# A change to a kernel

A Trainium2 kernel in raw Bass. Each change is traced through the code before it is run; then its result is given, and at the end why.

## The inputs

The reference program's inputs, by name, type and shape:

~~~text
L0_attn_x: float32 [1, 2048, 128]
L0_attn_in_proj_w: float32 [772, 128]
L0_attn_conv_w: float32 [512, 4]
L0_attn_conv_b: float32 [512]
L0_attn_dt_bias: float32 [4]
L0_attn_A_log: float32 [4]
L0_attn_D: float32 [4]
L0_attn_norm_w: float32 [256]
L0_attn_out_proj_w: float32 [128, 256]
L0_attn_ln_w: float32 [128]
L0_attn_ln_b: float32 [128]
L0_ffn_wqkv: float32 [2, 128, 1536]
L0_ffn_q_scale: float32 [2, 64]
L0_ffn_k_scale: float32 [2, 64]
L0_ffn_wo: float32 [2, 512, 128]
L0_ffn_ln_g: float32 [2, 128]
L0_ffn_ln_b: float32 [2, 128]
L0_ffn_w1: float32 [2, 128, 682]
L0_ffn_b1: float32 [2, 682]
L0_ffn_w2: float32 [2, 341, 128]
L0_ffn_b2: float32 [2, 128]
L1_attn_w_down_q: float32 [64, 128]
L1_attn_w_down_kv: float32 [64, 128]
L1_attn_w_up_q: float32 [1024, 64]
L1_attn_w_up_k: float32 [1024, 64]
L1_attn_w_up_v: float32 [1024, 64]
L1_attn_w_out: float32 [128, 1024]
L1_attn_ln_scale: float32 [128]
L1_attn_ln_bias: float32 [128]
L1_ffn_input_ids: int32 [2, 64]
L1_ffn_gate_w: float32 [16, 128]
L1_ffn_gate_b: float32 [16]
L1_ffn_w13: float32 [16, 128, 128]
L1_ffn_w2: float32 [16, 128, 64]
L1_ffn_w13_s: float32 [128, 128]
L1_ffn_w2_s: float32 [128, 64]
~~~

## The kernel

This version passes the check below. Parts that the changes do not touch are left out, as marked.

~~~python
import concourse.bass as bass
from concourse import mybir
from concourse.alu_op_type import AluOpType as ALU
from contextlib import ExitStack
import numpy as np
F32 = mybir.dt.float32
F32R = mybir.dt.float32r
BF16 = mybir.dt.bfloat16
ACT = mybir.ActivationFunctionType
AX = mybir.AxisListType
P = 128
D = 128
S = 2048
T = S // P
CH = 512
NC = S // CH
EPS = 1e-5
class Chain:
    def __init__(self, eng, sem):
        self.eng, self.sem, self.n = eng, sem, 0
    def __call__(self, ins):
        self.n += 1
        ins.then_inc(self.sem, 1)
        self.eng.wait_ge(self.sem, self.n)
class Space:
# ... lines 26 to 33 left out
    def sb(self, name, shape, dt=F32):
        return self.stack.enter_context(self.nc.sbuf_tensor(f"{self.name}.{name}", shape, dt))
    def ps(self, name, shape, dt=F32):
        return self.stack.enter_context(self.nc.psum_tensor(f"{self.name}_{name}", shape, dt))
    def sem(self, name):
        holder = self.nc.semaphore(f"{self.name}_{name}")
        sem = holder.__enter__()
        Space.used.append((holder, sem))
        return sem
def clear_semaphores(nc):
    with nc.Block() as block:
        @block.gpsimd
        def _(pool):
            for _, sem in Space.used:
                pool.sem_clear(sem)
    while Space.used:
        Space.used.pop()[0].__exit__(None, None, None)
def normalise(nc, name, src, dst, scale=None, shift=None, residual=None):
    with Space(nc, name) as sp:
# ... lines 53 to 55 left out
        eps = sp.sb("eps", [P, 1])
        order, var_ready, std_ready = sp.sem("order"), sp.sem("var"), sp.sem("std")
        scaled, eps_ready, shifted = sp.sem("scaled"), sp.sem("eps_ready"), sp.sem("shifted")
        with nc.Block() as block:
            @block.vector
            def _(dve):
                nc.vector.memset(eps[:], EPS).then_inc(eps_ready, 1)
# ... lines 63 to 67 left out
                ins.then_inc(var_ready, 1)
                dve.wait_ge(std_ready, 1)
# ... lines 70 to 72 left out
                dve.wait_ge(var_ready, 1)
# ... lines 74 to 77 left out
                else:
                    for t in range(T):
                        nc.vector.scalar_tensor_tensor(out=dst[:, t], in0=src[:, t], scalar=moments[:, t, 0:1],
                                                       in1=scale, op0=ALU.subtract, op1=ALU.mult).then_inc(scaled, 1)
                    dve.wait_ge(shifted, 1)
# ... lines 83 to 86 left out
            if scale is not None:
                @block.gpsimd
                def _(pool):
                    nc.gpsimd.tensor_tensor(residual[:], residual[:], shift.unsqueeze(1).broadcast_to([P, T, D]),
                                            ALU.add).then_inc(shifted, 1)
            @block.scalar
            def _(act):
                act.wait_ge(eps_ready, 1)
                act.wait_ge(var_ready, 1)
                nc.scalar.activation(spread[:], moments[:, :, 1], ACT.Sqrt,
                                     bias=eps[:, 0:1]).then_inc(std_ready, 1)
# ... lines 98 to 100 left out
def state_space(nc, dram, const, x_tok, out_tok):
    ident, upto, after, ones = const["ident"], const["upto"], const["after"], const["ones"]
    HP = HEADS_S * P
    with Space(nc, "ss") as sp:
# ... lines 105 to 115 left out
        w_loaded = sp.sem("w_loaded")
        dt_bias, a_log, skip = rows[:, 0:4], rows[:, 4:8], rows[:, 8:12]
        ln_w, ln_b = rows[:, 12:12 + D], rows[:, 12 + D:12 + 2 * D]
        with Space(nc, "ssa") as sa:
# ... lines 120 to 124 left out
            turn_done, xT_ready, pads = sa.sem("turn_done"), sa.sem("xT_ready"), sa.sem("pads")
            proj_done, raw_ready, conv_done = sa.sem("proj_done"), sa.sem("raw_ready"), sa.sem("conv_done")
            zdt_done, z_read, order = sa.sem("zdt_done"), sa.sem("z_read"), sa.sem("order")
            with nc.Block() as block:
                @block.sync
                def _(sync):
                    for dst, src in ((w_xbc, "w_xbc"), (w_zdt, "w_zdt"), (conv_w, "conv_w"), (conv_b, "conv_b"),
                                     (rows, "ss_rows"), (norm_w, "norm_w"), (w_out, "w_out_s")):
                        sync.dma_start(dst[:], dram[src]).then_inc(w_loaded, 16)
                @block.gpsimd
                def _(pool):
                    nc.gpsimd.memset(raw[:, :, 0:TAPS - 1], 0.0).then_inc(pads, 1)
                @block.tensor
                def _(pe):
                    pe.wait_ge(const["x_loaded"], 16)
                    pe.wait_ge(const["loaded"], const["count"])
# ... lines 141 to 163 left out
                def _(act):
# ... lines 165 to 171 left out
                    for ct in range(4):
# ... lines 173 to 179 left out
                        for c in range(NC):
                            n = ct * NC + c
                            act.wait_ge(proj_done, n + 1)
                            nc.scalar.activation(raw[:, ct % 2, TAPS - 1 + c * CH:TAPS - 1 + (c + 1) * CH],
                                                 proj[:, n % 4], ACT.Copy).then_inc(raw_ready, 1)
# ... lines 185 to 188 left out
                def _(dve):
                    link = Chain(dve, order)
                    dve.wait_ge(pads, 1)
                    dve.wait_ge(w_loaded, 7 * 16)
                    for ct in range(4):
                        dve.wait_ge(raw_ready, NC * (ct + 1))
                        link(nc.vector.tensor_scalar(xbc[:, ct], raw[:, ct % 2, 0:S], conv_w[:, ct, 0:1], None,
                                                     ALU.mult))
                        for k in range(1, TAPS):
                            ins = nc.vector.scalar_tensor_tensor(out=xbc[:, ct], in0=raw[:, ct % 2, k:k + S],
                                                                 scalar=conv_w[:, ct, k:k + 1], in1=xbc[:, ct],
                                                                 op0=ALU.mult, op1=ALU.add)
                            if k < TAPS - 1:
                                link(ins)
                        ins.then_inc(conv_done, 1)
# ... lines 204 to 207 left out
        with Space(nc, "ssb") as sb_:
            size = sb_.sb("size", [P, T, HEADS_S])
            top = sb_.sb("top", [P, T, HEADS_S])
# ... lines 211 to 215 left out
            d_v, d_a, order, sums_done, grown = (sb_.sem("d_v"), sb_.sem("d_a"), sb_.sem("order"),
                                                 sb_.sem("sums_done"), sb_.sem("grown"))
            with nc.Block() as block:
                @block.vector
                def _(dve):
# ... lines 221 to 236 left out
                    nc.vector.tensor_scalar(decay[:], decay[:], -1.0, DECAY_MIN, ALU.mult, ALU.max).then_inc(d_v, 1)
# ... lines 238 to 243 left out
                def _(act):
                    nc.scalar.activation(a_exp[:], a_log, ACT.Exp).then_inc(d_a, 1)
                    act.wait_ge(d_v, 1)
                    nc.scalar.activation(e[:], size[:], ACT.Exp, scale=-1.0).then_inc(d_a, 1)
                    act.wait_ge(d_v, 2)
                    nc.scalar.activation(lu[:], u[:], ACT.Ln).then_inc(d_a, 1)
                    act.wait_ge(sums_done, 1)
                    nc.scalar.activation(grow[:], sums[:, 0:3 * HT].rearrange("p (k n) -> p k n", k=3), ACT.Exp)\
                        .then_inc(grown, 1)
                @block.tensor
                def _(pe):
                    pe.wait_ge(d_v, 3)
                    flat = decay[:].rearrange("p t h -> p (t h)")
                    for k, mask in enumerate((upto, after, ones)):
                        ins = nc.tensor.matmul(sums[:, k * HT:(k + 1) * HT], mask[:], flat, start=True, stop=True)
                    ins.then_inc(sums_done, 1)
# ... lines 260 to 263 left out
        with Space(nc, "ssc") as sc:
# ... lines 265 to 281 left out
            m = {n: sc.sem(n) for n in names}
            h4 = "p (h q) -> p h q"
            with nc.Block() as block:
# ... lines 285 to 317 left out
                def _(pool):
                    def steps_of(c):
                        if c >= 2:
                            pool.wait_ge(m["front"], c - 1)
                        nc.gpsimd.tensor_tensor(steps[:, c % 2].rearrange(h4, h=HEADS_S),
                                                upto[:].unsqueeze(1).broadcast_to([P, HEADS_S, P]),
                                                per_head(decay[:, c], P), ALU.mult).then_inc(m["steps_ready"], 1)
# ... lines 325 to 339 left out
                def _(act):
                    for c in range(T):
                        act.wait_ge(m["front"], c + 1)
                        if c >= 2:
                            act.wait_ge(m["st_done"], c - 1)
                            act.wait_ge(m["x_ready"], c - 1)
                        nc.scalar.activation(xb[:, c % 2], turned[:, c % 2, 0:3 * P], ACT.Copy)\
                            .then_inc(m["xb_ready"], 1)
                        if c >= 2:
                            act.wait_ge(m["mix_ready"], c - 1)
                        nc.scalar.activation(fade[:, c % 2], between[:, c % 2], ACT.Exp).then_inc(m["fade_ready"], 1)
                @block.vector
                def _(dve):
# ... lines 353 to 366 left out
                    for c in range(T):
# ... lines 368 to 377 left out
                        nc.vector.tensor_tensor(nxt, nxt, st_ps[:, 0:INNER], ALU.add).then_inc(m["state_ready"], 1)
# ... lines 379 to 383 left out
                        nc.vector.tensor_tensor(y[:], y[:], y_ps[:, c % 2, 0:INNER], ALU.add).then_inc(m["y_read"], 1)
                        dve.wait_ge(m["y_read"], c + 1)
                        link(nc.vector.tensor_tensor(y[:], y[:], x_sk[:, c % 2], ALU.add))
                        nc.vector.tensor_tensor(gate[:, c], gate[:, c], y[:], ALU.mult).then_inc(m["gated"], 1)
        with Space(nc, "ssd") as sd:
# ... lines 389 to 392 left out
            eps = sd.sb("eps", [P, 1])
            turned = sd.ps("turned", [P, 2, CH])
            prod = sd.ps("prod", [P, 2, CH])
            m = {n: sd.sem(n) for n in ("turn_done", "yT_ready", "prod_done", "out_ready", "total_ready", "rms_ready",
                                        "order", "eps_ready", "sq")}
            with nc.Block() as block:
                @block.tensor
                def _(pe):
                    def turn(t):
                        if t >= 2:
                            pe.wait_ge(m["yT_ready"], t - 1)
                        for k in range(2):
                            ins = nc.tensor.transpose(turned[:, t % 2, k * P:(k + 1) * P], gate[:, t, k * P:(k + 1) * P],
                                                      ident[:])
                        ins.then_inc(m["turn_done"], 1)
                    turn(0)
                    for t in range(T):
                        if t + 1 < T:
                            turn(t + 1)
# ... lines 412 to 414 left out
                        for k in range(2):
                            ins = nc.tensor.matmul(prod[:, t % 2, 0:D], yT[:, t % 2, k * P:(k + 1) * P], w_out[:, k],
# ... lines 417 to 419 left out
                def _(act):
# ... lines 421 to 427 left out
                    nc.scalar.activation(rms[:], total[:], ACT.Sqrt, bias=eps[:, 0:1], scale=1.0 / INNER)\
                        .then_inc(m["total_ready"], 1)
                    for t in range(T):
# ... lines 431 to 433 left out
                        nc.scalar.activation(yT[:, t % 2], turned[:, t % 2, 0:INNER], ACT.Copy)\
                            .then_inc(m["yT_ready"], 1)
                @block.vector
                def _(dve):
                    nc.vector.memset(eps[:], EPS).then_inc(m["eps_ready"], 1)
                    dve.wait_ge(m["total_ready"], 1)
                    nc.vector.reciprocal(rms[:], rms[:]).then_inc(m["rms_ready"], 1)
                    dve.wait_ge(m["rms_ready"], 1)
                    for t in range(T):
                        dve.wait_ge(m["prod_done"], t + 1)
                        nc.vector.scalar_tensor_tensor(out=out_tok[:, t], in0=prod[:, t % 2, 0:D],
                                                       scalar=rms[:, t:t + 1], in1=x_tok[:, t], op0=ALU.mult,
                                                       op1=ALU.add).then_inc(m["out_ready"], 1)
        normalise(nc, "ssn", out_tok, out_tok, ln_w, ln_b, x_tok)
    normalise(nc, "n0", out_tok, out_tok)
    clear_semaphores(nc)
DEPTH = 2
HEADS_L, HEAD_L, WINDOW = 8, 64, 64
INNER_L = HEADS_L * HEAD_L
PAIRS = HEADS_L // 2
KEYS = WINDOW + P
HIDDEN = 341
HID_T = 3
NORM_MIN = 1e-12
MASKED = -1e30
def attention_layer(nc, dram, const, tables, layer, src, dst):
    with Space(nc, f"la{layer}") as sp:
        wqkv = sp.sb("wqkv", [P, 3 * INNER_L])
        wrot = sp.sb("wrot", [P, 2 * INNER_L])
        scales = sp.sb("scales", [P, 4])
        wo = sp.sb("wo", [P, PAIRS, D])
        qkT = sp.sb("qkT", [P, 2 * PAIRS, S])
        loaded = sp.sem("loaded")
# ... lines 467 to 473 stand in the diff
    N = F * NC
    LAG = F + 3
    LIFT = 2.0 ** 20
    with Space(nc, f"lp{layer}") as s:
        hT = s.sb("hT", [P, S + 1])
        square = s.sb("square", [P, 2, CH])
        rotated = s.sb("rotated", [P, 2, CH])
        turned_by = s.sb("turned_by", [P, 2, CH])
        norms = s.sb("norms", [64, S])
        parts = s.sb("parts", [64, S], F32R)
        unit = s.sb("unit", [64, 1])
        shared = s.ps("shared", [P, 2, CH])
        plain = s.ps("plain", [P, 2, CH])
        swapped = s.ps("swapped", [P, 2, CH])
        sums = s.ps("sums", [P, 1, CH])
        v_ps = s.ps("v_ps", [P, 1, CH])
        m = {n: s.sem(n) for n in ("turn_done", "low_ready", "high_ready", "zeroed", "proj_done", "square_ready",
                                   "cos_done", "sin_done", "rot_ready", "sums_done", "norms_ready", "v_done",
                                   "v_read", "unit_set", "ln_ready", "inv_ready", "coarse_ready", "parts_ready",
                                   "spread_done", "scaled")}
        def cols(c):
            return slice(c * CH, (c + 1) * CH)
        with nc.Block() as block:
            @block.sync
            def _(sync):
                for d, n in ((wqkv, f"wqkv{layer}"), (wrot, f"wrot{layer}"), (scales, f"scales{layer}"),
                             (wo, f"wo{layer}")):
                    sync.dma_start(d[:], dram[n]).then_inc(loaded, 16)
            @block.tensor
            def _(pe):
                for g in range(NC):
# ... lines 505 to 507 left out
                    for k in range(4):
                        ins = nc.tensor.transpose(shared[:, g % 2, k * P:(k + 1) * P], src[:, 4 * g + k], ident[:])
                    ins.then_inc(m["turn_done"], 1)
                pe.wait_ge(loaded, 4 * 16)
                pe.wait_ge(tables["loaded"], tables["count"])
                pe.wait_ge(m["zeroed"], 1)
                def sum_squares(n):
                    c, f = divmod(n, F)
# ... lines 516 to 520 left out
                def spread(n):
                    c, f = divmod(n, F)
# ... lines 523 to 527 left out
                for n in range(N + LAG):
                    c, f = divmod(n, F)
# ... lines 530 to 552 left out
            def _(act):
                for g in range(NC):
                    act.wait_ge(m["turn_done"], g + 1)
                    nc.scalar.activation(hT[0:64, cols(g)], shared[0:64, g % 2], ACT.Copy).then_inc(m["low_ready"], 1)
# ... lines 557 to 564 left out
                for n in range(N + 1):
                    if n < N:
# ... lines 567 to 571 left out
                        if n % 2:
                            t = n // 2
                            act.wait_ge(m["v_done"], t + 1)
                            nc.scalar.activation(v[:, t], v_ps[:, 0], ACT.Copy).then_inc(m["v_read"], 1)
# ... lines 576 to 578 left out
            def _(dve):
# ... lines 580 to 592 left out
                for n in range(N + LAG):
# ... lines 594 to 613 left out
                    if n >= LAG:
# ... lines 615 to 619 left out
                        nc.vector.tensor_tensor(q, q, shared[:, w % 2], ALU.mult).then_inc(m["scaled"], 1)
            @block.gpsimd
            def _(pool):
                for n in range(N):
                    c, f = divmod(n, F)
                    pool.wait_ge(m["cos_done"], n + 1)
                    pool.wait_ge(m["sin_done"], n + 1)
                    nc.gpsimd.tensor_tensor(qkT[:, f, cols(c)], rotated[:, n % 2], turned_by[:, n % 2], ALU.add)\
                        .then_inc(m["rot_ready"], 1)
def attend_local(nc, const, layer, band, qkT, v, wo, src, dst):
    ident = const["ident"]
# ... lines 631 to 634 left out
    with Space(nc, f"lt{layer}") as s:
        probs = s.sb("probs", [P, 2, HH, W])
        before = s.sb("before", [P, 2, HH * P])
# ... lines 638 to 645 left out
        prod = s.ps("prod", [P, CH])
        names = ["zeroed", "sim_done", "max_ready", "bias_ready", "exp_done", "recip_ready", "probs_ready",
                 "turn_done", "own_ready", "before_ready", "o_done", "oT_ready", "prod_done", "added"]
        m = {n: s.sem(n) for n in names}
        def first_key(u):
            return WINDOW if u < 2 else 0
        with nc.Block() as block:
            @block.tensor
            def _(pe):
                def front(u):
                    t, half = divmod(u, 2)
                    lo = first_key(u)
                    if u >= 2:
                        pe.wait_ge(m["exp_done"], u - 1)
                    for b in range(2):
                        bank = sim[:, u % 2, b]
# ... lines 662 to 670 left out
                def turn(u):
                    pe.wait_ge(m["probs_ready"], u + 1)
                    if u >= 1:
                        pe.wait_ge(m["own_ready"], u)
                        pe.wait_ge(m["before_ready"], u)
                    for h in range(HH):
                        nc.tensor.transpose(before_ps[:, h * P:(h + 1) * P], probs[:, u % 2, h, 0:P], ident[:])
                        ins = nc.tensor.transpose(own_ps[:, h * P:(h + 1) * P], probs[:, u % 2, h, P:], ident[:])
                    ins.then_inc(m["turn_done"], 1)
                def values(u):
                    t, half = divmod(u, 2)
# ... lines 682 to 697 left out
                def output(t):
# ... lines 699 to 701 left out
                    for k in range(PAIRS):
                        ins = nc.tensor.matmul(prod[:, 0:D], qkT[:, k, t * P:(t + 1) * P], wo[:, k], start=(k == 0),
# ... lines 704 to 706 left out
                for u in range(U + 3):
# ... lines 708 to 713 left out
                    if u < U:
                        turn(u)
            @block.scalar
            def _(act):
                act.wait_ge(m["zeroed"], 1)
                def exps(u):
                    lo = first_key(u)
                    act.wait_ge(m["bias_ready"], u + 1)
                    for b in range(2):
                        for k in range(2):
                            slot = 2 * b + k
                            ins = nc.scalar.activation(probs[:, u % 2, slot, WINDOW + lo:],
                                                       sim[:, u % 2, b, k * KEYS + lo:(k + 1) * KEYS], ACT.Exp,
# ... lines 727 to 730 left out
                for u in range(U + 1):
                    if u >= 1:
# ... lines 733 to 735 left out
                        nc.scalar.activation(own[:, (u - 1) % 2], own_ps[:], ACT.Copy).then_inc(m["own_ready"], 1)
                    if u + 1 < U:
                        exps(u + 1)
                    if u >= 1:
                        t, half = divmod(u - 1, 2)
                        act.wait_ge(m["o_done"], u)
                        nc.scalar.activation(qkT[:, 2 * half:2 * half + 2, t * P:(t + 1) * P],
                                             oT_ps[:, 0:2 * P].rearrange("p (k n) -> p k n", k=2), ACT.Copy)\
                            .then_inc(m["oT_ready"], 1)
            @block.vector
            def _(dve):
                nc.vector.memset(probs[:], 0.0).then_inc(m["zeroed"], 1)
                def biases(u):
                    dve.wait_ge(m["sim_done"], u + 1)
                    lo = first_key(u)
                    scores = sim[:, u % 2, :, 0:2 * KEYS].rearrange("p b (k n) -> p b k n", k=2)[:, :, :, lo:]
# ... lines 752 to 754 left out
                    nc.vector.tensor_scalar(bias[:, u % 2], most[:, u % 2], -SCALE, None, ALU.mult)\
                        .then_inc(m["bias_ready"], 1)
                def divide(u):
                    dve.wait_ge(m["exp_done"], u + 1)
                    nc.vector.reciprocal(total[:, u % 2], total[:, u % 2]).then_inc(m["recip_ready"], 1)
                    dve.wait_ge(m["recip_ready"], u + 1)
                    p = probs[:, u % 2, :, WINDOW:]
                    nc.vector.tensor_tensor(p, p, total[:, u % 2].unsqueeze(2).broadcast_to([P, HH, KEYS]),
                                            ALU.mult).then_inc(m["probs_ready"], 1)
                biases(0)
                for u in range(U + 3):
                    if 1 <= u <= U:
                        dve.wait_ge(m["turn_done"], u)
                        if u >= 3:
                            dve.wait_ge(m["o_done"], u - 2)
                        nc.vector.tensor_copy(before[:, (u - 1) % 2], before_ps[:]).then_inc(m["before_ready"], 1)
                    if u < U:
                        divide(u)
                    if u + 1 < U:
                        biases(u + 1)
                    if u >= 3 and u % 2:
# ... lines 776 to 783 stand in the diff
        b1 = sp.sb("b1", [P, 2, HID_T])
        w2 = sp.sb("w2", [P, HID_T, D])
        b2 = sp.sb("b2", [P, D])
        norm = sp.sb("norm", [P, 2])
        hT = sp.sb("hT", [P, S])
        hidden = sp.sb("hidden", [P, HID_T, S])
        gelu = sp.sb("gelu", [P, 2, CH])
        stats = sp.sb("stats", [P, T, 6])
# ... lines 792 to 797 stand in the diff
            a_ps = s.ps("a_ps", [P, 2, CH])
            g_ps = s.ps("g_ps", [P, 2, CH])
# ... lines 800 to 839 stand in the diff
                        if n >= 2:
                            pe.wait_ge(m["hidden_ready"], n - 1)
                        hc = hT[:, c * CH:(c + 1) * CH]
                        nc.tensor.matmul(g_ps[:, n % 2], w1[:, 1, f * P:(f + 1) * P], hc, start=True, stop=True)\
                            .then_inc(m["g_done"], 1)
                        nc.tensor.matmul(a_ps[:, n % 2], w1[:, 0, f * P:(f + 1) * P], hc, start=True, stop=True)\
                            .then_inc(m["a_done"], 1)
                    def down(t):
                        pe.wait_ge(m["hidden_ready"], HID_T * (t // 4 + 1))
                        if t >= 2:
                            pe.wait_ge(m["added"], t - 1)
                        for f in range(HID_T):
# ... lines 852 to 867 stand in the diff
                        nc.scalar.activation(spread[:, tiles], moments[:, tiles, 1], ACT.Sqrt, bias=eps[:, 0:1])\
                            .then_inc(m["std_ready"], 1)
                    for n in range(NC * HID_T):
                        act.wait_ge(m["g_done"], n + 1)
                        if n >= 2:
                            act.wait_ge(m["hidden_ready"], n - 1)
                        f = n % HID_T
                        nc.scalar.activation(gelu[:, n % 2], g_ps[:, n % 2], ACT.Gelu, bias=b1[:, 1, f:f + 1])\
                            .then_inc(m["gelu_ready"], 1)
# ... lines 877 to 885 stand in the diff
                        dve.wait_ge(m["stats_ready"], g + 1)
# ... lines 887 to 896 stand in the diff
                        dve.wait_ge(m["recip_ready"], g + 1)
                        dve.wait_ge(m["var_ready"], g + 1)
                        for t in range(4 * g, 4 * g + 4):
# ... lines 900 to 933 stand in the diff
            copy32 = s.sb("copy32", [64, 2 * PAIRS, P])
            got = s.sem("got")
            with nc.Block() as block:
                @block.sync
                def _(sync):
                    for n in ("cos", "sin", "head_sum"):
# ... lines 940 to 945 stand in the diff
                    nc.vector.tensor_copy(tables["band"][:], band32[:])
                    nc.vector.tensor_copy(tables["head_copy"][:], copy32[:])
        for layer in range(DEPTH):
            attention_layer(nc, dram, const, tables, layer, x if layer == 0 else cur, cur)
            clear_semaphores(nc)
        with nc.Block() as block:
            @block.vector
            def _(dve):
                nc.vector.tensor_tensor(x[:], x[:], cur[:], ALU.add)
    normalise(nc, "n1", x, x)
HEADS_G, HEAD_G, LATENT = 16, 64, 64
PAIRS_G = HEADS_G // 2
QW = 4 * P
UNITS = HEADS_G * NC
RT = 4
QH = QW // 2
HALVES = S // QH
NEAR = 8
FAR = T - NEAR
RUN = FAR * 32
def latent_attention(nc, dram, const, x, acc):
    ident = const["ident"]
# ... lines 968 to 970 left out
    with Space(nc, "g") as sp:
# ... lines 972 to 974 left out
        waves_loaded = sp.sem("waves_loaded")
        normalise(nc, "gn", x, acc)
        with Space(nc, "ga") as s:
            norm = s.sb("norm", [P, 2])
# ... lines 979 to 986 left out
            m = {n: s.sem(n) for n in ("loaded", "turn_done", "hT_ready", "down_done", "c_ready", "v_done", "m_done",
                                       "doubled", "copied")}
            with nc.Block() as block:
                @block.sync
                def _(sync):
                    for d, n in ((norm, "g_norm"), (w_down, "w_down"), (w_v, "w_v"), (w_o, "w_o")):
                        sync.dma_start(d[:], dram[n]).then_inc(m["loaded"], 16)
                    sync.dma_start(waves[:], dram["g_waves"]).then_inc(waves_loaded, 16)
                @block.tensor
                def _(pe):
                    for g in range(NC):
                        if g >= 2:
                            pe.wait_ge(m["hT_ready"], g - 1)
                        for k in range(4):
                            ins = nc.tensor.transpose(turned[:, g % 2, k * P:(k + 1) * P], acc[:, 4 * g + k], ident[:])
                        ins.then_inc(m["turn_done"], 1)
                    pe.wait_ge(m["loaded"], 4 * 16)
# ... lines 1004 to 1013 left out
                    for k in range(2):
                        if k:
                            pe.wait_ge(m["copied"], 2)
                        for h in range(8 * k, 8 * k + 8):
                            rows = slice(h % 2 * 64, h % 2 * 64 + 64)
                            at = h // 2 % 4
                            for half in range(2):
                                ins = nc.tensor.matmul(m_ps[half * 64:half * 64 + 64, h % 2, at * P:(at + 1) * P],
# ... lines 1022 to 1024 left out
                def _(dve):
                    dve.wait_ge(m["loaded"], 4 * 16)
                    for g in range(NC):
                        dve.wait_ge(m["turn_done"], g + 1)
                        nc.vector.tensor_scalar(hT[:, g * CH:(g + 1) * CH], turned[:, g % 2], norm[:, 0:1],
                                                norm[:, 1:2], ALU.mult, ALU.add).then_inc(m["hT_ready"], 1)
                    dve.wait_ge(m["turn_done"], NC)
                    nc.vector.tensor_scalar(acc[:], x[:], 2.0, None, ALU.mult).then_inc(m["doubled"], 1)
# ... lines 1033 to 1048 left out
                def _(pool):
                    nc.gpsimd.memset(mixers[:, 0:2], 0.0)
# ... lines 1051 to 1071 left out
        m = {n: sp.sem("m_" + n) for n in
# ... lines 1073 to 1085 left out
        def send_keys(sync, turn, at, half):
            sync.wait_ge(m["low_ready"], PIECES + 2 * half + 1)
# ... lines 1088 to 1097 left out
        def load_w(sync, turn, pair):
            sync.dma_start(w_up[:, turn], dram["w_up"][bass.ds(pair, 1), :, :].rearrange("a p n -> (a p) n"))\
                .then_inc(w_loaded[turn], 16)
# ... lines 1101 to 1133 left out
            def _(pool):
                nc.gpsimd.memset(near[:], 0.0).then_inc(m["zeroed"], 1)
                for n in range(PIECES):
                    pool.wait_ge(m["first_free"], 2 * n + 2)
                    nc.gpsimd.tensor_tensor(cos_part[:, n % 2], cos_part[:, n % 2], sin_part[:, n % 2], ALU.add)\
                        .then_inc(m["roped"], 1)
                nc.gpsimd.memset(zero[:], 0.0)
                nc.gpsimd.memset(mixed[:], 0.0)
                nc.gpsimd.memset(sums[:], 1.0)
                nc.gpsimd.memset(recip[:], 1.0)
            @block.tensor
            def _(pe):
                pe.wait_ge(w_loaded[0], 16)
                for n in range(PIECES):
                    kind, c_ = n % 2, n // 2
                    for swap in range(2):
                        use = 2 * n + swap
                        if use >= 4:
                            pe.wait_ge(m["first_free"], use - 3)
                        projected(score[:, use % 4], 0, kind, swap, slice(c_ * CH, (c_ + 1) * CH))\
                            .then_inc(m["first_full"], 1)
# ... lines 1155 to 1181 left out
            def _(act):
                for n in range(PIECES):
                    kind, c_ = n % 2, n // 2
                    act.wait_ge(m["roped"], n + 1)
                    if kind == 0 and c_:
                        act.wait_ge(m["k_loaded"], 64 * c_)
                    nc.scalar.activation(first_part(n, 0), cos_part[:, n % 2], ACT.Copy)\
                        .then_inc(m["high_ready"], 1)
# ... lines 1190 to 1201 left out
        def take_piece(act, half, kind):
            act.wait_ge(m["raw_free"], 2 * half + 1 + kind)
            act.wait_ge(m["piece_full"], 2 * half + 1 + kind)
            nc.scalar.activation(raw[:, kind], side[:, kind], ACT.Copy).then_inc(m["piece_taken"], 1)
# ... lines 1206 to 1209 left out
        def copy_tiles(act, w, r, tiles):
            nc.scalar.activation(near[:, w, tiles, r * P:(r + 1) * P], turned[:].rearrange("p (t n) -> p t n", n=P),
                                 ACT.Copy).then_inc(m["near_copied"], 1)
# ... lines 1213 to 1226 left out
        def mix(pe, w, tiles):
            for t in tiles:
                half = slice(t % 2 * 64, t % 2 * 64 + 64)
# ... lines 1230 to 1238 left out
        def take_mixed(act, count):
            act.wait_ge(m["mix_done"], count)
            nc.scalar.activation(mixed[:], mix_ps[:], ACT.Copy).then_inc(m["mixed_ready"], 1)
# ... lines 1242 to 1246 left out
        def take_output(act, U):
            act.wait_ge(m["out_full"], U + 1)
            act.wait_ge(m["added"], U + 1)
            nc.scalar.activation(scaled[:], side[:, 0], ACT.Copy).then_inc(m["out_taken"], 1)
        def add_output(pool, w, chunk, U):
            a = acc[:, 4 * chunk:4 * chunk + 4].rearrange("p t d -> p (t d)")
            pool.wait_ge(m["out_taken"], U + 1)
            pool.wait_ge(m["recip_ready"], U + 1)
# ... lines 1255 to 1259 left out
            nc.gpsimd.tensor_tensor(a, a, scaled[:], ALU.add).then_inc(m["added"], 1)
        def reciprocals(dve, w, U):
# ... lines 1262 to 1265 left out
            nc.vector.reciprocal(recip[:, w], recip[:, w]).then_inc(m["recip_ready"], 1)
# ... lines 1267 to 1280 left out
        def make_parts(pool, g, j, at, half, kind):
# ... lines 1282 to 1284 left out
            pool.wait_ge(m["piece_taken"], 2 * half + 2 + kind)
# ... lines 1286 to 1288 left out
            nc.gpsimd.tensor_tensor(total, total, both[:, QH:], ALU.add).then_inc(m["order"], 1)
            pool.wait_ge(m["order"], n + 2)
            if kind == 0:
                high, low = k_part[:, 0], k_part[:, 1]
                pool.wait_ge(m["k_loaded"], 256 + 64 * half)
# ... lines 1294 to 1296 left out
            nc.gpsimd.tensor_tensor(high, total, zero[:].broadcast_to([P, QH]), ALU.add).then_inc(m["order"], 1)
            pool.wait_ge(m["order"], n + 3)
            nc.gpsimd.tensor_tensor(low, total, high.bitcast(F32), ALU.subtract).then_inc(m["low_ready"], 1)
            pool.wait_ge(m["low_ready"], PIECES + 2 * half + 1 + kind)
            pool.sem_inc(m["raw_free"], 1)
        MIXED_AT = (range(4, 8), range(8, 12), range(12, T), range(0, 4))
        with nc.Block() as block:
# ... lines 1304 to 1355 left out
            def _(pe):
# ... lines 1357 to 1360 left out
                with pe.Fori(0, PAIRS_G // 2) as i:
                    for turn in range(2):
                        g = 2 * i + turn
                        for j in range(NC):
                            for w in range(2):
                                U = 8 * g + 2 * j + w
                                for r in range(RT):
# ... lines 1368 to 1398 left out
                                    if w == 0 and r == 1:
                                        pe.wait_ge(w_loaded[1 - turn], 16 * (i + 1 + turn))
# ... lines 1401 to 1420 left out
            def _(dve):
                dve.sem_inc(m["recip_ready"], 2)
# ... lines 1423 to 1438 left out
            def _(act):
# ... lines 1440 to 1443 left out
                with act.Fori(0, PAIRS_G // 2) as i:
                    for turn in range(2):
                        g = 2 * i + turn
                        for j in range(NC):
                            for w in range(2):
                                U = 8 * g + 2 * j + w
                                H = 8 * g + 2 * j
                                for r in range(RT):
# ... lines 1452 to 1460 left out
                                    else:
# ... lines 1462 to 1464 left out
                                        act.wait_ge(m["recip_ready"], U + 3)
# ... lines 1466 to 1480 left out
EXPERTS, TOP, HID_E = 16, 4, 64
ROUTE = 2.5
GROUPS = EXPERTS // 2 + 1
def experts(nc, dram, const, x):
    ident = const["ident"]
    E = EXPERTS
    with Space(nc, "e") as sp:
# ... lines 1488 to 1494 left out
        w_loaded = sp.sem("w_loaded")
        with Space(nc, "ea") as s:
# ... lines 1497 to 1511 left out
            m = {n: s.sem(n) for n in ("loaded", "turn_done", "xT_ready", "score_done", "score_ready", "zeroed",
# ... lines 1513 to 1515 left out
                def _(sync):
                    for d, n in ((router, "router"), (rows, "router_bias"), (lower, "lower"), (copy32, "head_copy")):
                        sync.dma_start(d[:], dram[n]).then_inc(m["loaded"], 16)
                    for d, n in ((w_gate, "w_gate"), (w_up, "w_up_e"), (w_down, "w_down_e")):
                        sync.dma_start(d[:], dram[n]).then_inc(w_loaded, 16)
# ... lines 1521 to 1540 left out
                def _(act):
                    for g in range(NC):
                        act.wait_ge(m["turn_done"], g + 1)
                        nc.scalar.activation(xT[:, g * CH:(g + 1) * CH], turned[:, g % 2], ACT.Copy)\
                            .then_inc(m["xT_ready"], 1)
                    act.wait_ge(m["score_done"], 1)
                    nc.scalar.activation(score[:].rearrange("p t e -> p (t e)"), score_ps[:, 0:T * E], ACT.Sigmoid)\
                        .then_inc(m["score_ready"], 1)
                @block.gpsimd
                def _(pool):
                    nc.gpsimd.memset(comb[:], 0.0).then_inc(m["zeroed"], 1)
# ... lines 1552 to 1585 left out
        with Space(nc, "eb") as s:
            hidden = s.sb("hidden", [P, GROUPS, S])
# ... lines 1588 to 1591 left out
            prod = s.ps("prod", [P, 2, CH])
            m = {n: s.sem(n) for n in ("g_done", "u_done", "silu_ready", "mult_done", "hidden_ready", "prod_done",
                                       "added")}
            with nc.Block() as block:
# ... lines 1596 to 1624 left out
                def _(act):
                    for n in range(NC * GROUPS):
                        act.wait_ge(m["g_done"], n + 1)
                        if n >= 2:
                            act.wait_ge(m["mult_done"], n - 1)
                        nc.scalar.activation(gated[:, n % 2], g_ps[:, n % 2], ACT.Silu).then_inc(m["silu_ready"], 1)
                @block.vector
                def _(dve):
# ... lines 1633 to 1647 left out
                            dve.sem_inc(m["hidden_ready"], 1)
                    def add(t):
                        dve.wait_ge(m["prod_done"], t + 1)
                        nc.vector.tensor_tensor(x[:, t], x[:, t], prod[:, t % 2, 0:D], ALU.add).then_inc(m["added"], 1)
# ... lines 1652 to 1659 left out
def build(nc, dram, out, stages=4):
    with Space(nc, "top") as top:
        x_tok = top.sb("x_tok", [P, T, D])
        const = {n: top.sb(n, [P, P]) for n in ("ident", "upto", "after", "ones")}
        const["ident16"] = top.sb("ident16", [P, P], BF16)
        const["x_loaded"], const["loaded"] = nc.alloc_semaphore("x_loaded"), nc.alloc_semaphore("consts_loaded")
# ... lines 1666 to 1670 left out
            def _(sync):
                sync.dma_start(x_tok[:], dram["x"].rearrange("(t p) d -> p t d", p=P)).then_inc(const["x_loaded"], 16)
                for n in ("ident", "upto", "after"):
                    sync.dma_start(const[n][:], dram[n]).then_inc(const["loaded"], 16)
            @block.vector
            def _(dve):
                nc.vector.memset(const["ones"][:], 1.0)
                dve.wait_ge(const["loaded"], const["count"])
                nc.vector.tensor_copy(const["ident16"][:], const["ident"][:])
# ... lines 1680 to 1691 left out
                def _(sync):
                    sync.dma_start(out.rearrange("(t p) d -> p t d", p=P), last[:]).then_inc(stored, 16)
                    sync.wait_ge(stored, 16)
def _layout(i):
# ... lines 1696 to 1714 left out
    half = np.arange(0, HEAD_L, 2, dtype=np.float32)
# ... lines 1716 to 1774 left out
    w2 = np.concatenate([f["L1_ffn_w2"], f["L1_ffn_w2_s"][None], np.zeros((1, D, HID_E), np.float32)])
    a["w_down_e"] = w2.transpose(0, 2, 1).reshape(GROUPS, P, D).transpose(1, 0, 2)
    return {n: np.ascontiguousarray(v) for n, v in a.items()}
def kernel(**inputs):
# ... lines 1779 to 1784 left out
    dram = {n: nc.dram_tensor(n, a.shape, _mybir.dt.from_np(a.dtype), kind="ExternalInput").ap()
# ... lines 1786 to 1790 left out
~~~

## The check

Each version is built for the chip and then run in the instruction-level simulator with its race detector on. The run must end, and the outputs must be finite and agree with the reference within bounds. A version can fail by a data race, a semaphore race, a deadlock, NaN or inf, wrong values, a read of memory that it has not written, or a refusal by the build. The simulator fills memory that was never written with NaN and refuses most reads of bytes that still belong to an earlier tile.

## Change 1, to the kernel above

~~~diff
--- before.py
+++ after.py
@@ -467,7 +467,7 @@
         v = sp.sb("v", [P, T, INNER_L])
         project_qkv(nc, dram, const, tables, layer, src, wqkv, wrot, scales, wo, qkT, v, loaded)
         attend_local(nc, const, layer, tables["band"], qkT, v, wo, src, dst)
-    feed_forward(nc, dram, const, layer, dst)
+    feed_forward(nc, dram, const, tables, layer, dst)
 def project_qkv(nc, dram, const, tables, layer, src, wqkv, wrot, scales, wo, qkT, v, loaded):
     ident, head_sum, head_copy = const["ident"], tables["head_sum"], tables["head_copy"]
     F = 2 * PAIRS
@@ -776,8 +776,10 @@
                         t = (u - 3) // 2
                         dve.wait_ge(m["prod_done"], t + 1)
                         nc.vector.tensor_tensor(dst[:, t], prod[:, 0:D], src[:, t], ALU.add).then_inc(m["added"], 1)
-def feed_forward(nc, dram, const, layer, x):
-    ident = const["ident"]
+def feed_forward(nc, dram, const, tables, layer, x):
+    ident, moved = const["ident"], tables["moved"]
+    HALF = D // 2
+    GROUP = 4 * HALF
     with Space(nc, f"ff{layer}") as sp:
         h = sp.sb("h", [P, T, D])
         w1 = sp.sb("w1", [P, 2, HID_T * P])
@@ -792,6 +794,7 @@
         moments = sp.sb("moments", [P, T, 2])
         spread = sp.sb("spread", [P, T])
         eps = sp.sb("eps", [P, 1])
+        warm = sp.sb("warm", [P, 1])
         loaded = sp.sem("loaded")
         with Space(nc, f"fp{layer}") as s:
             turned = s.ps("turned", [P, 2, CH])
@@ -800,40 +803,40 @@
             prod = s.ps("prod", [P, 2, CH])
             m = {n: s.sem(n) for n in ("turn_done", "hT_ready", "a_done", "g_done", "gelu_ready", "hidden_ready",
                                        "prod_done", "added", "biased", "half_ready", "eps_set", "stats_ready",
-                                       "var_ready", "std_ready", "recip_ready", "h_ready")}
-            shifted = [s.sem(f"shifted{g}") for g in range(NC)]
+                                       "var_ready", "std_ready", "recip_ready", "h_ready", "shift_done",
+                                       "shift_taken")}
+            def shifted(g, lo=0):
+                return prod[:, g // 2, g % 2 * GROUP + lo * HALF:(g % 2 + 1) * GROUP].rearrange("p (t d) -> p t d",
+                                                                                               d=HALF)
             with nc.Block() as block:
                 @block.sync
                 def _(sync):
-                    half = slice(D // 2, D)
-                    for g in range(NC):
-                        lo, hi = 4 * g, 4 * g + 4
-                        sync.dma_start(h[1:P, lo:hi, half], x[0:P - 1, lo:hi, half]).then_inc(shifted[g], 16)
-                        first = max(lo, 1)
-                        sync.dma_start(h[0:1, first:hi, half], x[P - 1:P, first - 1:hi - 1, half])\
-                            .then_inc(shifted[g], 16)
-                    for d, n in ((w1, "w1"), (b1, "b1"), (w2, "w2"), (b2, "b2"), (norm, "ffn_norm")):
+                    for d, n in ((norm, "ffn_norm"), (w1, "w1"), (b1, "b1"), (w2, "w2"), (b2, "b2")):
                         sync.dma_start(d[:], dram[f"{n}{layer}"]).then_inc(loaded, 16)
                 @block.gpsimd
                 def _(pool):
-                    nc.gpsimd.memset(h[0:1, 0, D // 2:D], 0.0)
-                    nc.gpsimd.tensor_copy(h[:, :, 0:D // 2], x[:, :, 0:D // 2]).then_inc(m["half_ready"], 1)
+                    for g in range(NC):
+                        tiles = slice(4 * g, 4 * g + 4)
+                        nc.gpsimd.tensor_copy(h[:, tiles, 0:HALF], x[:, tiles, 0:HALF]).then_inc(m["half_ready"], 1)
                     pool.wait_ge(loaded, 5 * 16)
-                    for g in range(NC):
-                        pool.wait_ge(shifted[g], 32)
-                    pool.wait_ge(m["half_ready"], 1)
+                    pool.wait_ge(m["shift_done"], NC)
+                    pool.wait_ge(m["half_ready"], NC)
                     nc.gpsimd.tensor_tensor(x[:], x[:], b2[:].unsqueeze(1).broadcast_to([P, T, D]), ALU.add)\
                         .then_inc(m["biased"], 1)
                 @block.tensor
                 def _(pe):
-                    for g in range(NC):
+                    def shift(g):
+                        first = 1 if g == 0 else 0
+                        nc.tensor.matmul(shifted(g), moved[:, 0:P], x[:, 4 * g:4 * g + 4, HALF:], start=True, stop=False)
+                        nc.tensor.matmul(shifted(g, first), moved[:, P:], x[:, 4 * g - 1 + first:4 * g + 3, HALF:],
+                                         start=False, stop=True).then_inc(m["shift_done"], 1)
+                    def turn(g):
                         pe.wait_ge(m["h_ready"], g + 1)
                         if g >= 2:
                             pe.wait_ge(m["hT_ready"], g - 1)
                         for k in range(4):
                             ins = nc.tensor.transpose(turned[:, g % 2, k * P:(k + 1) * P], h[:, 4 * g + k], ident[:])
                         ins.then_inc(m["turn_done"], 1)
-                    pe.wait_ge(loaded, 5 * 16)
                     def up(n):
                         c, f = divmod(n, HID_T)
                         pe.wait_ge(m["hT_ready"], c + 1)
@@ -852,16 +855,32 @@
                             ins = nc.tensor.matmul(prod[:, t % 2, 0:D], hidden[:, f, t * P:(t + 1) * P], w2[:, f],
                                                    start=(f == 0), stop=(f == HID_T - 1))
                         ins.then_inc(m["prod_done"], 1)
+                    for g in range(NC):
+                        shift(g)
+                    turn(0)
+                    turn(1)
+                    pe.wait_ge(loaded, 5 * 16)
                     for c in range(NC + 1):
                         if c < NC:
                             for f in range(HID_T):
                                 up(c * HID_T + f)
+                        if c + 2 < NC:
+                            turn(c + 2)
+                        if c == 1:
+                            pe.wait_ge(m["shift_taken"], NC)
                         if c:
                             for t in range(4 * (c - 1), 4 * c):
                                 down(t)
                 @block.scalar
                 def _(act):
+                    def take(g):
+                        act.wait_ge(m["shift_done"], g + 1)
+                        nc.scalar.activation(h[:, 4 * g:4 * g + 4, HALF:], shifted(g), ACT.Copy)\
+                            .then_inc(m["shift_taken"], 1)
                     act.wait_ge(m["eps_set"], 1)
+                    nc.scalar.activation(warm[:], eps[:], ACT.Sqrt)
+                    for g in range(NC):
+                        take(g)
                     for g in range(NC):
                         tiles = slice(4 * g, 4 * g + 4)
                         act.wait_ge(m["var_ready"], g + 1)
@@ -877,9 +896,9 @@
                 @block.vector
                 def _(dve):
                     nc.vector.memset(eps[:], EPS).then_inc(m["eps_set"], 1)
-                    dve.wait_ge(m["half_ready"], 1)
                     def moments_of(g):
-                        dve.wait_ge(shifted[g], 32)
+                        dve.wait_ge(m["half_ready"], g + 1)
+                        dve.wait_ge(m["shift_taken"], g + 1)
                         for t in range(4 * g, 4 * g + 4):
                             ins = nc.vector.bn_stats(stats[:, t], h[:, t])
                         ins.then_inc(m["stats_ready"], 1)
@@ -887,10 +906,7 @@
                         for t in range(4 * g, 4 * g + 4):
                             ins = nc.vector.bn_aggr(moments[:, t], stats[:, t])
                         ins.then_inc(m["var_ready"], 1)
-                    moments_of(0)
-                    for g in range(NC):
-                        if g + 1 < NC:
-                            moments_of(g + 1)
+                    def centre(g):
                         tiles = slice(4 * g, 4 * g + 4)
                         dve.wait_ge(m["std_ready"], g + 1)
                         nc.vector.reciprocal(spread[:, tiles], spread[:, tiles]).then_inc(m["recip_ready"], 1)
@@ -900,34 +916,52 @@
                             ins = nc.vector.tensor_scalar(h[:, t], h[:, t], moments[:, t, 0:1], spread[:, t:t + 1],
                                                           ALU.subtract, ALU.mult)
                         ins.then_inc(m["h_ready"], 1)
-                    dve.wait_ge(loaded, 5 * 16)
-                    for g in range(NC):
+                    def take_turned(g):
                         dve.wait_ge(m["turn_done"], g + 1)
                         nc.vector.tensor_scalar(hT[:, g * CH:(g + 1) * CH], turned[:, g % 2], norm[:, 0:1],
                                                 norm[:, 1:2], ALU.mult, ALU.add).then_inc(m["hT_ready"], 1)
+                    def hide(n):
+                        c, f = divmod(n, HID_T)
+                        dve.wait_ge(m["gelu_ready"], n + 1)
+                        dve.wait_ge(m["a_done"], n + 1)
+                        nc.vector.scalar_tensor_tensor(out=hidden[:, f, c * CH:(c + 1) * CH], in0=a_ps[:, n % 2],
+                                                       scalar=b1[:, 0, f:f + 1], in1=gelu[:, n % 2], op0=ALU.add,
+                                                       op1=ALU.mult).then_inc(m["hidden_ready"], 1)
                     def add(t):
                         dve.wait_ge(m["prod_done"], t + 1)
                         dve.wait_ge(m["biased"], 1)
                         nc.vector.tensor_tensor(x[:, t], x[:, t], prod[:, t % 2, 0:D], ALU.add).then_inc(m["added"], 1)
-                    for c in range(NC + 1):
-                        if c < NC:
-                            for f in range(HID_T):
-                                n = c * HID_T + f
-                                dve.wait_ge(m["gelu_ready"], n + 1)
-                                dve.wait_ge(m["a_done"], n + 1)
-                                nc.vector.scalar_tensor_tensor(out=hidden[:, f, c * CH:(c + 1) * CH],
-                                                               in0=a_ps[:, n % 2], scalar=b1[:, 0, f:f + 1],
-                                                               in1=gelu[:, n % 2], op0=ALU.add, op1=ALU.mult)\
-                                    .then_inc(m["hidden_ready"], 1)
-                        if c:
-                            for t in range(4 * (c - 1), 4 * c):
-                                add(t)
+                    moments_of(0)
+                    moments_of(1)
+                    centre(0)
+                    centre(1)
+                    dve.wait_ge(loaded, 5 * 16)
+                    take_turned(0)
+                    moments_of(2)
+                    take_turned(1)
+                    moments_of(3)
+                    hide(0)
+                    centre(2)
+                    hide(1)
+                    centre(3)
+                    hide(2)
+                    take_turned(2)
+                    for c in range(1, NC):
+                        for f in range(HID_T):
+                            hide(c * HID_T + f)
+                        if c == 1:
+                            take_turned(3)
+                        for t in range(4 * (c - 1), 4 * c):
+                            add(t)
+                    for t in range(T - 4, T):
+                        add(t)
 def local_transformer(nc, dram, const, x, cur):
     with Space(nc, "lt") as sp:
         tables = {"cos": sp.sb("cos", [P, 2, S]), "sin": sp.sb("sin", [P, 2, S]),
                   "band": sp.sb("band", [P, 2 * KEYS], BF16),
                   "head_sum": sp.sb("head_sum", [P, 2 * PAIRS, 64]),
                   "head_copy": sp.sb("head_copy", [64, 2 * PAIRS, P], F32R),
+                  "moved": sp.sb("moved", [P, 2 * P]),
                   "loaded": nc.alloc_semaphore("tables_loaded"), "count": 3 * 16}
         with Space(nc, "lc") as s:
             band32 = s.sb("band32", [P, 2 * KEYS])
@@ -940,6 +974,11 @@
                         sync.dma_start(tables[n][:], dram[n]).then_inc(tables["loaded"], 16)
                     sync.dma_start(band32[:], dram["band"]).then_inc(got, 16)
                     sync.dma_start(copy32[:], dram["head_copy"]).then_inc(got, 16)
+                @block.gpsimd
+                def _(pool):
+                    nc.gpsimd.memset(tables["moved"][:, 0:1], 0.0)
+                    nc.gpsimd.memset(tables["moved"][:, P + 1:], 0.0)
+                    nc.gpsimd.tensor_copy(tables["moved"][:, 1:P + 1], const["ident"][:])
                 @block.vector
                 def _(dve):
                     dve.wait_ge(got, 32)
~~~

### Trace

1. The hunks in order.
 - Call site: `feed_forward` receives `tables`.
 - Header: `moved = tables["moved"]`, `HALF` = 64, `GROUP` = 256.
 - New SBUF tile `warm` [P,1].
 - Semaphores: four `shifted{g}` go; `shift_done` and `shift_taken` arrive. `shifted(g, lo)` becomes a view of PSUM `prod`.
 - Sync: the eight shifting DMAs go and `norm` is loaded first.
 - Pool: four copies into the first half of `h`, then the `b2` add behind new waits.
 - PE: `shift`, `turn`, and a new order with `turn(c + 2)` between `up` and `down`.
 - Scalar: `take(g)` copies `prod` to the second half of `h`; a warming Sqrt is added.
 - Vector: the same work, interleaved by hand.
 - `local_transformer`: `moved` [P,256], built on Pool.

2. Contents of `moved`. Column 0 is zero, columns 1 to 128 are `ident`, and columns 129 to 255 are zero. The three Pool writes are disjoint, and none reads another's bytes.
 With `moved[:, 0:P]` as stationary operand, out[m] = x[m-1] and out[0] = 0. With `moved[:, P:]`, only column 0 is nonzero, at row 127, so out[0] = x[127] of the rhs tile and all other rows get zero. Both are the wanted shift.
 `const["ident"]` was loaded before this block: `build` and `state_space` wait on `const["loaded"]` in earlier blocks. The readers of `moved` are in later blocks.

3. Shapes of the shift.
 - g=0: the first matmul writes columns 0:256 of bank 0 from tiles 0..3. The second has `first` = 1 and writes columns 64:256 from `x[:, 0:3]`. Both sides are 3×64, and tile 0 row 0 stays zero as the removed memset had it.
 - g=1: columns 256:512 of bank 0, second rhs `x[:, 3:7]`.
 - g=2 and g=3: columns 0:256 and 256:512 of bank 1, with second rhs `x[:, 7:11]` and `x[:, 11:15]`.
 Each output is at most 256 fp32, inside one bank. Operands are fp32 in SBUF and the output is fp32 in PSUM, which the engine may write.

4. Do the starts damage each other's sums? `shift(0)` issues start then stop, and only then does `shift(1)` issue `start=True` in the same bank. The Trainium skill's PSUM page says `first_mm` clears the bits of the whole 2 KiB bank, not the data. Group 0 has no accumulation left by then, and matmuls on this engine complete in program order. The values stand; bits left from `shift` are cleared again by the `down` matmul with `start=(f == 0)`.

5. Who reads bank 0 while PE works in it? The PE lines are `for g in range(NC): shift(g)`, and `shift` has no wait. The increment `.then_inc(m["shift_done"], 1)` sits on the second matmul of each group. The scalar engine runs `act.wait_ge(m["shift_done"], g + 1)` and then reads `shifted(g)`.
 - At g=0 the wait passes at value 1, when only `shift(0)` is complete. The read covers `prod[:, 0, 0:256]`, bank 0, all 128 partitions. PE's next two matmuls, `shift(1)`, write `prod[:, 0, 256:512]`: bank 0, all four quadrants.
 - Nothing makes PE wait for `shift_taken` before `shift(1)`; its only wait is `if c == 1: pe.wait_ge(m["shift_taken"], NC)`, much later. Nothing makes `take(0)` wait for `shift_done` of 2.
 The byte ranges are disjoint, yet the PSUM page states that a TensorE write and a ScalarE read of one bank and quadrant at one time raise `PSUM_COLLISION` even at disjoint columns, with wrong data for the reader. It says to guard by bank and quadrant, not by address.

6. Does timing or another wait close this? `take(0)` stands behind `act.wait_ge(m["eps_set"], 1)` and the warming Sqrt. These delay the scalar engine but create no order with PE: `eps_set` comes from the vector engine. The pair stays unordered on every schedule. Bank 1 repeats it: `take(2)` passes at `shift_done` 3 while `shift(3)` writes `prod[:, 1, 256:512]`. The finding holds twice per layer.

7. Reuse of `prod` by `down`. `down(0)` follows the wait for `shift_taken` ≥ 4, so all four reads are complete. That use is closed.

8. Accesses to `x` and `h`. Pool's in-place `b2` add waits `shift_done` ≥ 4 and `half_ready` ≥ 4, so PE's and Pool's reads of `x` are over; `add(t)` waits `biased`. `bn_stats` on group g waits `half_ready` and `shift_taken` ≥ g+1, so both halves of `h` are written. `centre` waits `var_ready` ≥ g+1 before rewriting `h`, and `turn` waits `h_ready`. Removing the DMAs removes all waits on `shifted{g}`, and none remains.

9. Deadlock, first trips. `centre(0)`, `centre(1)` give `h_ready` 2; PE turns 0 and 1; DVE waits `loaded`, takes turned 0 (turn_done 1), runs `moments_of(2)`, takes turned 1, then `moments_of(3)`. That brings `var_ready` to 4 before `hide(0)`, so the scalar engine's four Sqrt steps finish before its first Gelu.
 `up(2)` needs `hidden_ready` 1, from `hide(0)`. `turn(2)` needs `h_ready` 3, from `centre(2)` right after `hide(0)`, and `hT_ready` 1. `take_turned(2)` needs `turn_done` 3, issued after `up(2)`. No cycle.

10. Middle and last trips. At c=1, `up(3)` needs `hT_ready` 2, and `up(5)` needs `hidden_ready` 4, from `hide(3)`. `turn(3)` needs `h_ready` 4, given by `centre(3)`, and DVE takes it after `hide(5)`. Then `down` 0..3 pairs with `add` 0..3. At c=3 `up` 9..11 and `down` 8..11 match `hide` and `add`; the last `down` 12..15 matches `range(T - 4, T)`. The counts balance.

11. Other details. `warm` is written and never read, and its input `eps` is set under `eps_set`. `norm` and `b1` are read on DVE after `loaded` ≥ 80; scalar's `b1` is behind `g_done`, which PE issues after the same wait. SBUF growth is 1 KiB for `moved` plus small `warm`; `prod` adds no bank.

12. Weighing. Values, shapes, counts and progress all hold. The one fault is step 5: the scalar engine reads half a PSUM bank while PE, ordered by nothing, writes the other half. It is unordered on every schedule, and the check counts a PSUM bank conflict as a data race. The remaining doubt is whether the detector compares banks or only bytes, since the bytes are disjoint. The forecast is a data race at `take(0)` against `shift(1)`.

Verdict before the run: it fails with a data race (chance of passing: 27 in 100).

### Result

The version failed with a data race.

~~~text
PsumBankConflict: PSUM bank conflict (core 0): Activation READ(fp0_prod) and the earlier PE WRITE(fp0_prod) both use PSUM bank 6, partitions 0-31, and nothing orders them: the earlier instruction is PE instruction #1215 and engine Activation is only synchronized with PE instructions through #1213.
Prior Instruction I-4455 :  PE Matmult out=[dt.float32@fp0_prod_set+256:[[1024, 128], [1, 256]]] in=[dt.float32@top.x_tok_set+448:[[2048, 128], [128, 4], [1, 64]], dt.float32@lt.moved_set+128:[[256, 128], [1, 128]]] start_tensor_calc=False stop_tensor_calc=True tile_size=(128, 128) tile_position=(0, 0)  update:S[fp0_shift_done]++1
Current Instruction I-4613 : ACT Activation wait:S[fp0_shift_done]>=1 out=[dt.float32@ff0.h_set+64:[[2048, 128], [128, 4], [1, 64]]] in=[dt.float32@fp0_prod_set:[[1024, 128], [1, 256]], 0, 1, 0] func=ActivationFunctionType.Copy  update:S[fp0_shift_taken]++1
~~~

## Trying a fix

Step 5 found it. PE #1215, writing `fp0_prod_set+256`, is the second matmul of `shift(1)`; the Activation read with `fp0_shift_done` >= 1 is `take(0)`, synchronized only through #1213, the end of `shift(0)`. Each take must wait for its bank's second group, in both banks.

~~~diff
--- before.py
+++ after.py
@@ -875,5 +875,5 @@
                 def _(act):
                     def take(g):
-                        act.wait_ge(m["shift_done"], g + 1)
+                        act.wait_ge(m["shift_done"], g // 2 * 2 + 2)
                         nc.scalar.activation(h[:, 4 * g:4 * g + 4, HALF:], shifted(g), ACT.Copy)\
                             .then_inc(m["shift_taken"], 1)
~~~

The waits become 2, 2, 4, 4, so both groups of a bank are written before either is read, and PE may fill bank 1 during reads of bank 0. All four shifts run without waiting, so no deadlock follows; `down` still waits for four takes. The remaining doubt is a fault hidden behind this one, such as columns 0:64 of group 0, whose only matmul has `stop=False`, or a slip in the interleaved Vector order. Chance of passing: 85 in 100.

The patched version passed the check.

The run confirms that waits of 2, 2, 4 and 4 order every `take` behind both groups of its bank, and that the hand-interleaved order holds in the simulator; the patched version was not run on a chip. The patch cures the fault. It gives up only the unsafe overlap of `take(0)` with `shift(1)` and of `take(2)` with `shift(3)`; reads of bank 0 may still overlap the filling of bank 1. Another place to mend is `shifted`, by giving each group a bank of its own. `turned`, `a_ps`, `g_ps` and `prod` already fill all eight banks, two each, so two banks would have to be borrowed from the first three, and their next writer would have to be ordered after the takes.

## Why change 1 failed

The rule comes from the message and the Trainium skill's PSUM page: accesses by two engines to one bank and quadrant must be ordered, even at disjoint columns. Before the change, DMAs filled the second half of `h`, and `prod` held one product per bank, which `down` replaced only after a wait for `added`.

A run on a chip could be harmed: if the accesses overlap, the page gives error 1004 and mostly wrong data for the reader (not run).

The trace in hindsight. Step 5 decided the case and holds. The result settles the doubt left in step 12, whether the detector "compares banks or only bytes": it reported a bank conflict although the ranges are disjoint. The patched version also mends the second pair, named in step 6, `take(2)` against `shift(3)`, which no run reported by itself. Its pass agrees with the progress argued in steps 9 and 10. Step 2's ordering of the `moved` writes before later blocks rests on block boundaries that no printed line states.

To carry over. When a change packs several matmul groups into one PSUM bank and another engine evacuates them one by one, check that each read is ordered against every matmul into that bank that writes a quadrant the read covers, not only against its own group's columns.
